# A change to a kernel

A Trainium2 kernel in raw Bass. Each change is traced through the code before it is run; then its result is given, and at the end why.

## The inputs

From the reference program:

~~~python
kernel_name = 'mk_sandwich_d1_jaxref_r8_f96c2a'
~~~

The reference program's inputs, by name, type and shape:

~~~text
L0_attn_x: float32 [1, 2048, 128]
L0_attn_Wq: float32 [128, 128]
L0_attn_bq: float32 [128]
L0_attn_Wk: float32 [128, 128]
L0_attn_bk: float32 [128]
L0_attn_Wv: float32 [128, 128]
L0_attn_bv: float32 [128]
L0_attn_Wo: float32 [128, 128]
L0_attn_bo: float32 [128]
L0_ffn_w1_w: float32 [512, 128]
L0_ffn_w1_s: float32 [512]
L0_ffn_w2_w: float32 [512, 128]
L0_ffn_w2_s: float32 [512]
L0_ffn_h1_w: float32 [512, 512]
L0_ffn_h1_s: float32 [512]
L0_ffn_h2_w: float32 [512, 512]
L0_ffn_h2_s: float32 [512]
L0_ffn_w3_w: float32 [128, 512]
L0_ffn_w3_s: float32 [128]
~~~

## The kernel

This version passes the check below. Parts that the changes do not touch are left out, as marked.

~~~python
import numpy as np
import concourse.bass as bass
from concourse import mybir
from contextlib import ExitStack
T = 2048
C = 128
H = 16
D = C // H
P = 128
HG = 4
G = H // HG
CH = 512
NC = T // CH
TPC = CH // P
F = 512
FT = F // P
PARTS = 3
KR = PARTS * PARTS * D
VW = D + 1
EPS = 1e-5
LOWEST = -3.0e38
ROPE_BASE = 10000.0
COLS = NC * HG * CH
STEPS = sum(TPC * (c + 1) for c in range(NC))
FIRST_STEP = [sum(TPC * (b + 1) for b in range(c)) for c in range(NC)]
# ... lines 26 to 50 stand in the diff
        t[engine] = start + cost
# ... lines 52 to 83 stand in the diff
            dve_due.remove(due)
            dve_task(due[1], due[0])
    if in_loop:
        for c in range(CUT_CHUNK):
# ... lines 88 to 133 stand in the diff
            if not dve_due:
                break
            due = min(dve_due)
            dve_due.remove(due)
            dve_task(due[1], due[0])
            continue
        start, _, kind, item = min(found, key=lambda f: (max(f[0], t["pe"]), f[1]))
        if dve_due and min(dve_due)[0] < start and start > t["pe"]:
            t["pe"] = max(t["pe"], min(dve_due)[0])
            dve_catch_up(t["pe"])
# ... lines 144 to 209 stand in the diff
    ALU, ACT, AX = mybir.AluOpType, mybir.ActivationFunctionType, mybir.AxisListType
    parts_dram = nc.dram_tensor("parts_dram", [2, NC, PARTS, D, H * CH], bf16, kind="Internal").ap()
    ctx = ExitStack()
    with ctx:
        def sb(name, shape, dt=f32):
            return ctx.enter_context(nc.sbuf_tensor(name, shape, dt))
        def sem(name):
            return ctx.enter_context(nc.semaphore(name))
        QA = sb("QA", [P, COLS], bf16)
        KM = sb("KM", [P, COLS], bf16)
        KE = sb("KE", [P, COLS], bf16)
        PR = sb("PR", [P, RING, HG, CH])
        VA = sb("VA", [P, G, T // P, HG, VW])
        VG = sb("VG", [P, T // P, HG, VW])
        X = sb("X", [P, T // P, C])
# ... lines 225 to 229 left out
        pieces3 = sb("pieces3", [P, TPC, PARTS, 2 * C], bf16)
        piecesT = sb("piecesT", [P, 2 * PARTS, CH], bf16)
# ... lines 232 to 238 left out
        identb = sb("identb", [P, P], bf16)
        mask = sb("mask", [P, CH])
        rope = sb("rope", [P, T // P, 2, 2, D // 2])
        junk = sb("junk", [P, 4, CH], bf16)
        mpart = sb("mpart", [P, HG * TPC, NC])
        mx = sb("mx", [P, HG * TPC])
        mres = sb("mres", [P, HG * TPC])
        mneg = sb("mneg", [P, P], bf16)
# ... lines 247 to 259 left out
        def tile2(at):
            return work[:, at:at + TPC * 2 * C].rearrange("p (j n) -> p j n", j=TPC)
        qk, ra, rb, qr, qres = (tile2(n * TPC * 2 * C) for n in range(5))
        w12 = work[:, 0:2 * F].rearrange("p (a n) -> p a n", a=2)
        h1 = work[:, 2 * F:2 * F + FT * F].rearrange("p (k n) -> p k n", k=FT)
        h2 = work[:, 2 * F + FT * F:2 * F + 2 * FT * F].rearrange("p (k n) -> p k n", k=FT)
# ... lines 266 to 272 stand in the diff
        xn_turned, xt_ready, qkv_ready = sem("xn_turned"), sem("xt_ready"), sem("qkv_ready")
        qk_ready, ra_ready, qr_ready = sem("qk_ready"), sem("ra_ready"), sem("qr_ready")
        hi_ready, res_ready, mid_ready = sem("hi_ready"), sem("res_ready"), sem("mid_ready")
        lo_ready, pt_turned, pt_copied = sem("lo_ready"), sem("pt_turned"), sem("pt_copied")
        pt_stored = sem("pt_stored")
        nh_ready = sem("nh_ready")
        q_loaded = [sem(f"q_loaded{c}") for c in range(NC)]
        km_loaded = [sem(f"km_loaded{c}") for c in range(NC)]
        ke_loaded = [sem(f"ke_loaded{c}") for c in range(NC)]
# ... lines 282 to 288 stand in the diff
        o_copied, o_turned = sem("o_copied"), sem("o_turned")
        at_ready, a_turned, aT_ready = sem("at_ready"), sem("a_turned"), sem("aT_ready")
        proj_ready, proj_used = sem("proj_ready"), sem("proj_used")
        x2n_ready, x2n_turned = sem("x2n_ready"), sem("x2n_turned")
        x2t_ready = sem("x2t_ready")
        mlp_loaded = sem("mlp_loaded")
        up_ready, silu_done, up_used = sem("up_ready"), sem("silu_done"), sem("up_used")
        g1_in, g1_done, g2_in, g2_done = sem("g1_in"), sem("g1_done"), sem("g2_in"), sem("g2_done")
        y_ready, y_used, o_ready, o_stored = sem("y_ready"), sem("y_used"), sem("o_ready"), sem("o_stored")
        vstep = sem("vstep")
        alone = sem("alone")
# ... lines 300 to 302 left out
        def _(sp):
            for s in from_base:
                sp.sem_inc(s, BASE)
            sp.dma_start(X[:, :, :], x_in.rearrange("(t p) f -> p t f", p=P)).then_inc(x_loaded, 16)
            sp.dma_start(ident[:, :], ident_in).then_inc(w_loaded, 16)
            sp.dma_start(wqkv[:, :], wqkv_in).then_inc(w_loaded, 16)
            sp.dma_start(bqkv[:, :], bqkv_in.broadcast_to([P, 3 * C])).then_inc(w_loaded, 16)
            sp.dma_start(rope[:, :, :, :, :].rearrange("p t a b f -> p (t a b f)"), rope_in).then_inc(w_loaded, 16)
            sp.dma_start(mask[:, :], mask_in).then_inc(c_loaded, 16)
            sp.dma_start(wo[:, :], wo_in).then_inc(c_loaded, 16)
            sp.dma_start(bo[:, :], bo_in.broadcast_to([P, C])).then_inc(c_loaded, 16)
            sp.dma_start(s3[:, :], s3_in.broadcast_to([P, C])).then_inc(c_loaded, 16)
            sp.dma_start(scales[:, :, :].rearrange("p a m -> p (a m)"), scales_in).then_inc(c_loaded, 16)
            sp.dma_start(KE[KR:KR + PARTS, :], ones_in).then_inc(ones_loaded, 16)
            def load_q(g, c):
                for a in range(PARTS):
                    q = parts_dram[0, c, a, :, bass.ds(g * HG * CH, HG * CH)]
                    sp.dma_start(QA[a * PARTS * D:(a + 1) * PARTS * D, c * HG * CH:(c + 1) * HG * CH],
                                 q.unsqueeze(0).broadcast_to([PARTS, D, HG * CH])).then_inc(q_loaded[c], 16)
            def load_k(dst, loaded, g, c):
                for a in range(PARTS):
# ... lines 324 to 331 stand in the diff
            for c in range(NC):
                sp.wait_ge(pt_copied, TPC * (c + 1) + BASE)
                for i in range(2 * PARTS):
                    sp.dma_start(parts_dram[i // PARTS, c, i % PARTS].rearrange("d (h s) -> h d s", h=H),
                                 piecesT[:, i, :]).then_inc(pt_stored, 16)
                sp.wait_ge(pt_stored, 96 * (c + 1) + BASE)
                load_q(0, c)
                load_k(KM, km_loaded, 0, c)
                load_k(KE, ke_loaded, 0, c)
            sp.dma_start(w12[:, :, :].rearrange("p a n -> p (a n)"), w12_in).then_inc(mlp_loaded, 16)
            sp.dma_start(h1, h1_in.rearrange("(k p) n -> p k n", p=P)).then_inc(mlp_loaded, 16)
            sp.dma_start(h2, h2_in.rearrange("(k p) n -> p k n", p=P)).then_inc(mlp_loaded, 16)
            sp.dma_start(w3, w3_in.rearrange("(k p) n -> p k n", p=P)).then_inc(mlp_loaded, 16)
# ... lines 345 to 351 stand in the diff
                        load_q(g + dg, c)
                    elif kind == "ke":
                        sp.wait_ge(st_ready, 2 * (STEPS * (g + dg - 1) + FIRST_STEP[NC - 1] + TPC * (c + 1)))
# ... lines 355 to 361 stand in the diff
            with sp.Fori(0, G - 1) as g:
                stretch(g, LOOP["sp"])
            stretch(G - 1, [item for item in END["sp"] if item[0] == "neg"])
            with sp.Fori(0, NC) as c:
                sp.wait_ge(o_ready, c + 1)
                sp.dma_start(out_dram[bass.ds(c * CH, CH), :].rearrange("(j p) f -> p j f", p=P),
                             ob[:, :, :]).then_inc(o_stored, 16)
            sp.wait_ge(o_stored, 16 * NC + BASE)
        @block.tensor
        def _(pe):
            pe.wait_ge(w_loaded, 64)
            pe.wait_ge(idb_ready, 1)
            with pe.Fori(0, NC) as c:
                pe.wait_ge(xn_ready, c + 1)
                for j in range(TPC):
                    last = nc.tensor.transpose(PS[:, MAXB, j * P:(j + 1) * P], XN[:, j, :], ident[:, :])
                last.then_inc(xn_turned, 1)
                pe.wait_ge(xt_ready, c + 1)
                for j in range(TPC):
                    pe.wait_ge(qk_ready, TPC * c + BASE)
                    nc.tensor.matmul(PS[:, j, 0:3 * C], XT[:, j * P:(j + 1) * P], wqkv[:, :],
                                     start=True, stop=True).then_inc(qkv_ready, 1)
                for j in range(TPC):
                    pe.wait_ge(lo_ready, TPC * c + j + 1 + BASE)
                    if j >= 2:
# ... lines 387 to 428 stand in the diff
                            pe.wait_ge(negs_loaded[c], 16 * (grp + 1) + BASE)
                            pe.wait_ge(ke_loaded[c], 48 * (grp + 1))
                            if c == 0:
                                pe.wait_ge(ones_loaded, 16)
                        n = 2 * (FIRST_STEP[c] + kt) + h // 2
                        if h % 2 == 0 and not (isinstance(grp, int) and grp == 0 and n < 2):
                            pe.wait_ge(exp_done, 2 * STEPS * grp + n - 1)
                        k0 = (kt // TPC * HG + h) * CH + kt % TPC * P
                        q0 = (c * HG + h) * CH + off
                        last = nc.tensor.matmul(PS[:, h, off:CH], KE[0:KR + PARTS, k0:k0 + P],
                                                QA[0:KR + PARTS, q0:q0 + CH - off], start=True, stop=True)
# ... lines 440 to 446 stand in the diff
                        else:
                            pe.wait_ge(exp_done, 2 * (STEPS * grp + step + 1))
                        if kt == 0 and c == 0:
# ... lines 450 to 479 stand in the diff
                                                    wo[:, :], start=True, stop=True)
# ... lines 481 to 495 stand in the diff
                for m in range(FT):
                    if m >= 2:
                        pe.wait_ge(up_used, FT * c + m - 1 + BASE)
                    else:
                        pe.wait_ge(g2_done, FT * c + BASE)
                    for a in range(2):
                        last = nc.tensor.matmul(PS[:, 2 * (m % 2) + a, :], w12[:, a, m * P:(m + 1) * P],
# ... lines 503 to 505 left out
                for k in range(FT):
                    pe.wait_ge(up_used, FT * c + k + 1 + BASE)
                    for m in range(FT):
                        last = nc.tensor.matmul(PS[:, 4 + m, :], h1[:, k, m * P:(m + 1) * P], hA[:, k, :],
# ... lines 510 to 512 left out
                for k in range(FT):
                    pe.wait_ge(g1_done, FT * c + k + 1)
                    for m in range(FT):
                        last = nc.tensor.matmul(PS[:, m, :], h2[:, k, m * P:(m + 1) * P], hB[:, k, :],
# ... lines 517 to 519 left out
                for k in range(FT):
                    pe.wait_ge(g2_done, FT * c + k + 1 + BASE)
                    for j in range(TPC):
                        last = nc.tensor.matmul(PS[:, 4 + j, 0:C], hC[:, k, j * P:(j + 1) * P], w3[:, k, :],
# ... lines 524 to 526 left out
        def _(act):
            with act.Fori(0, NC) as c:
                act.wait_ge(xn_turned, c + 1 + BASE)
                act.wait_ge(qkv_ready, TPC * c + BASE)
                nc.scalar.activation(XT[:, :], PS[:, MAXB, :], ACT.Copy).then_inc(xt_ready, 1)
# ... lines 532 to 534 left out
                    nc.scalar.activation(pieces3[:, j, 0, :], qr[:, j, :], ACT.Copy).then_inc(hi_ready, 1)
                for j in range(TPC):
                    act.wait_ge(res_ready, TPC * c + j + 1)
                    nc.scalar.activation(pieces3[:, j, 1, :], qres[:, j, :], ACT.Copy).then_inc(mid_ready, 1)
# ... lines 539 to 545 stand in the diff
                for item in items:
                    c, grp = item[2], g + item[1]
                    if item[0] == "exp":
                        _, _, _, kt, off, pr = item
                        step = FIRST_STEP[c] + kt
                        if pr == 0 and not (isinstance(grp, int) and grp == 0 and step < RING):
                            act.wait_ge(pv_done, STEPS * grp + step - RING + 1)
                        act.wait_ge(st_ready, 2 * (STEPS * grp + step) + pr + 1)
                        nc.scalar.activation(PR[:, step % RING, 2 * pr:2 * pr + 2, off:CH],
                                             PS[:, 2 * pr:2 * pr + 2, off:CH], ACT.Exp).then_inc(exp_done, 1)
                    else:
                        act.wait_ge(pv_done, STEPS * grp + FIRST_STEP[c] + TPC * (c + 1))
                        if not (isinstance(grp, int) and grp == 0 and c == 0):
                            act.wait_ge(o_turned, NC * grp + c)
                        nc.scalar.activation(OT[:, :], PS[:, OB, :], ACT.Copy).then_inc(o_copied, 1)
            stretch(0, START["act"])
            with act.Fori(0, G - 1) as g:
                stretch(g, LOOP["act"])
            stretch(G - 1, END["act"])
            with act.Fori(0, NC) as c:
                for m in range(FT):
# ... lines 567 to 571 left out
                    nc.scalar.activation(silu[:, m % 2, :], PS[:, 2 * (m % 2), :], ACT.Silu,
                                         scale=scales[:, 0, m:m + 1]).then_inc(silu_done, 1)
                for m in range(FT):
                    act.wait_ge(g1_in, FT * c + m + 1)
                    nc.scalar.activation(hB[:, m, :], PS[:, 4 + m, :], ACT.Gelu,
                                         scale=scales[:, 2, m:m + 1]).then_inc(g1_done, 1)
                for m in range(FT):
                    act.wait_ge(g2_in, FT * c + m + 1)
                    nc.scalar.activation(hC[:, m, :], PS[:, m, :], ACT.Gelu,
                                         scale=scales[:, 3, m:m + 1]).then_inc(g2_done, 1)
        @block.gpsimd
        def _(pool):
# ... lines 584 to 602 left out
            def stretch(g, items):
                for item in items:
                    c, grp = item[2], g + item[1]
                    if item[0] == "rsqrt":
                        rsqrt(NC + 2 * c + item[3] + 1)
                    else:
                        _, _, _, kt, off = item
                        step = FIRST_STEP[c] + kt
                        pool.wait_ge(exp_done, 2 * (STEPS * grp + step + 1))
                        pool.sem_inc(alone, 1)
                        diag = PR[:, step % RING, :, off:off + P]
                        nc.gpsimd.affine_select(out=diag, in_=diag, compare_op=ALU.is_ge, fill=0.0, base=0,
                                                pattern=[[0, HG], [1, P]],
                                                channel_multiplier=-1).then_inc(masked, 1)
            stretch(0, START["pool"])
            with pool.Fori(0, G - 1) as g:
                stretch(g, LOOP["pool"])
            stretch(G - 1, END["pool"])
# ... lines 621 to 623 left out
        def _(dve):
# ... lines 625 to 629 left out
            def norm_stats(src, n):
# ... lines 631 to 633 left out
                dve.sem_inc(alone, 1)
# ... lines 635 to 642 left out
            nc.vector.memset(VA[:, :, :, :, D:VW].rearrange("p g t h v -> p (g t h) v"), 1.0)
            dve.wait_ge(w_loaded, 64)
            nc.vector.tensor_copy(identb[:, :], ident[:, :]).then_inc(idb_ready, 1)
            dve.wait_ge(x_loaded, 16)
            LINKS_P = 2 + TPC
            with dve.Fori(0, NC) as c:
                base[0], count[0] = LINKS_P * c, 0
                norm_stats(lambda j: X[:, bass.ds(TPC * c + j, 1), :].rearrange("p t f -> p (t f)"), c + 1)
                dve.wait_ge(xn_turned, c + BASE)
                for j in range(TPC):
                    last = normed(XN[:, j, :], X[:, bass.ds(TPC * c + j, 1), :].rearrange("p t f -> p (t f)"), j)
                last.then_inc(xn_ready, 1)
                for j in range(TPC):
                    dve.wait_ge(qkv_ready, TPC * c + j + 1 + BASE)
                    v = VA[:, :, bass.ds(TPC * c + j, 1), :, 0:D].rearrange("p g t h d -> p g (t h) d")
                    nc.vector.tensor_tensor(v, PS[:, j, 2 * C:3 * C].rearrange("p (g h d) -> p g h d", g=G, d=D),
                                            bqkv[:, 2 * C:3 * C].rearrange("p (g h d) -> p g h d", g=G, d=D), ALU.add)
                    nc.vector.tensor_tensor(qk[:, j, :], PS[:, j, 0:2 * C], bqkv[:, 0:2 * C],
# ... lines 661 to 678 left out
            nc.vector.memset(mneg[:, :], 0.0)
            dve.wait_ge(c_loaded, 80)
            dve.wait_ge(pt_copied, NC * TPC + BASE)
            nc.vector.memset(PS[:, OB, :], 0.0).then_inc(o_clear, 1)
            def stretch(g, items, links):
                base[0], count[0] = links, 0
                for item in items:
                    kind, c = item[0], item[2]
# ... lines 687 to 706 stand in the diff
                        link(nc.vector.scalar_tensor_tensor(out=mres[:, :], in0=mx[:, :], scalar=-1.0, in1=hi,
                                                            op0=ALU.mult, op1=ALU.subtract))
# ... lines 709 to 724 stand in the diff
                        nc.vector.tensor_tensor(dst.rearrange("p j (h d) -> p j h d", d=D), o[:, :, :, 0:D],
                                                r.broadcast_to([P, TPC, HG, D]), ALU.mult).then_inc(at_ready, 1)
                    elif kind == "a_copy":
                        dve.wait_ge(a_turned, c + 1)
                        nc.vector.tensor_copy(aT[:, :], PS[:, MISC, :]).then_inc(aT_ready, 1)
                    elif kind == "ln":
                        dve.wait_ge(proj_ready, c + 1)
                        y = PS[:, MISC, :].rearrange("p (j f) -> p j f", j=TPC)
                        bias = bo[:, :].unsqueeze(1).broadcast_to([P, TPC, C])
                        nc.vector.tensor_tensor(yb[:, :, :], y, bias, ALU.add).then_inc(proj_used, 1)
                        dve.wait_ge(proj_used, c + 1)
# ... lines 736 to 741 left out
                        xc = X[:, TPC * c:TPC * (c + 1), :]
                        link(nc.vector.tensor_tensor(xc, xc, yn[:, :, :], ALU.add))
                        norm_stats(lambda j: X[:, TPC * c + j, :], NC + 2 * c + 2)
                        for j in range(TPC):
                            last = normed(yn[:, j, :], X[:, TPC * c + j, :], j)
                        last.then_inc(x2n_ready, 1)
                    elif kind == "x_copy":
                        dve.wait_ge(x2n_turned, c + 1)
                        nc.vector.tensor_copy(X2T[:, c * CH:(c + 1) * CH], PS[:, MISC, :]).then_inc(x2t_ready, 1)
            def copy_values(grp):
                if not (isinstance(grp, int) and grp == 0):
                    dve.wait_ge(pv_done, STEPS * grp)
                vg = VA[:, bass.ds(grp, 1), :, :, :].rearrange("p g t h v -> p (g t h v)")
                nc.vector.tensor_copy(VG[:, :, :, :].rearrange("p t h v -> p (t h v)"), vg).then_inc(vg_ready, 1)
            def links_in(items):
                return sum({"neg_split": 4, "o_norm": 1}.get(item[0], 0) for item in items)
            copy_values(0)
            before, per = LINKS_P * NC + links_in(START["dve"]), links_in(LOOP["dve"])
            stretch(0, START["dve"], LINKS_P * NC)
            with dve.Fori(0, G - 1) as g:
                stretch(g, LOOP["dve"], before + per * g)
            stretch(G - 1, END["dve"], before + per * (G - 1))
            start = base[0] + count[0]
            LINKS_M = 3
            with dve.Fori(0, NC) as c:
                base[0], count[0] = start + LINKS_M * c, 0
                for m in range(FT):
                    dve.wait_ge(silu_done, FT * c + m + 1)
                    nc.vector.scalar_tensor_tensor(out=hA[:, m, :], in0=PS[:, 2 * (m % 2) + 1, :],
# ... lines 771 to 773 left out
                nc.vector.tensor_tensor(yb[:, :, :], PS[:, 4:8, 0:C],
# ... lines 775 to 782 left out
                nc.vector.tensor_tensor(ob[:, :, :], X[:, bass.ds(TPC * c, TPC), :], yn[:, :, :],
# ... lines 784 to 791 left out
def kernel(L0_attn_x, L0_attn_Wq, L0_attn_bq, L0_attn_Wk, L0_attn_bk, L0_attn_Wv, L0_attn_bv, L0_attn_Wo,
# ... lines 793 to 802 left out
    arrays = {
# ... lines 804 to 818 left out
        "ones": np.ones((PARTS, COLS), ml_dtypes.bfloat16),
    }
    nc = bacc.Bacc("TRN2", target_bir_lowering=False, num_devices=1)
    args = [nc.dram_tensor(f"in_{n}", a.shape, mybir.dt.from_np(a.dtype), kind="ExternalInput").ap()
# ... lines 823 to 827 left out
~~~

## The check

Each version is built for the chip and then run in the instruction-level simulator with its race detector on. The run must end, and the outputs must be finite and agree with the reference within bounds. A version can fail by a data race, a semaphore race, a deadlock, NaN or inf, wrong values, a read of memory that it has not written, or a refusal by the build. The simulator fills memory that was never written with NaN and refuses most reads of bytes that still belong to an earlier tile. The race detector takes semaphore waits and drains, with what follows from them, as order. Queue order serves between TensorE's matmuls and transposes, except in the row-tile case below; on another engine it does not order a compute instruction's write after an earlier compute instruction's read, whatever the distance. It also counts as data races, when nothing orders them, two engines on one PSUM bank and 32-partition quadrant, reads included; two matmuls from different row tiles of one tiling mode into one bank and quadrant; and two Pool instructions in which different Q7 cores both read or both write the same 16 partitions, the cores being counted from each operand's start partition. A wait on an engine's compute instruction covers its earlier compute instructions. Most reads of SBUF or PSUM bytes last written under another tensor's name are refused, padding included.

## Change 1, to the kernel above

~~~diff
--- before.py
+++ after.py
@@ -26,25 +26,42 @@
 FIRST_PIECE = [sum(HG * TPC * (b + 1) for b in range(c)) for c in range(NC)]
 PIECES = sum(HG * TPC * (c + 1) for c in range(NC))
 RING = 4
+NEG_AT = 2
+RINGED = PIECES + NC
+MAXBANKS = 3
 BASE = 1
-CUT_CHUNK, CUT_PIECE = 2, FIRST_PIECE[3] + 28
+CUT_CHUNK = 2
 LAG = 2
-PACE = 4
+PACE = 0
 def steps_of(dg, chunks):
     return [(dg, c, kt, max(0, kt - TPC * c) * P) for c in chunks for kt in range(TPC * (c + 1))]
-def pieces_of(dg, first, last):
-    every = [(dg, c, h, qt, kc) for c in range(NC) for kc in range(c + 1) for h in range(HG)
-             for qt in range(TPC)]
-    return every[first:last]
-def order(carried, steps, pieces, mlp_input=False):
+def piece_at(c, kc, h, qt):
+    n = (kc * HG + h) * TPC + qt
+    return FIRST_PIECE[c] + c + n + (1 if n >= NEG_AT else 0)
+def neg_at(c):
+    return FIRST_PIECE[c + 1] + c + 1 + NEG_AT if c < NC - 1 else RINGED
+def passed_before(grp, at):
+    if isinstance(grp, int) and grp == 0 and at <= NEG_AT:
+        return at
+    return RINGED * grp + at - 1
+CUT_AT = piece_at(NC - 1, 1, HG // 2, 2)
+def passages(dg, first, last):
+    every = {piece_at(c, kc, h, qt): (dg, c, h, qt, kc) for c in range(NC) for kc in range(c + 1)
+             for h in range(HG) for qt in range(TPC)}
+    every.update({neg_at(c): (dg, c) for c in range(NC - 1)})
+    every[NEG_AT] = (dg - 1, NC - 1)
+    return [every[n] for n in range(first, min(last, RINGED))]
+def order(carried, steps, ring, mlp_input=False):
     steps, in_loop = carried + steps, steps[-1][0] == 1
     pv_steps = steps if mlp_input else steps[:-LAG]
-    hop, width = 0.2, lambda p: CH if p[4] < p[1] else (p[3] + 1) * P
+    hop = 0.19
     lists = {"pe": [], "act": [], "dve": [], "pool": [], "sp": []}
     t = {"pe": 0.0, "act": 0.0, "dve": 0.0}
     small, dve_due, sp_due = [], [], []
-    exp_end, pv_end, piece_end, loaded = {n: 0.0 for n in range(2 * len(carried))}, {}, [], {}
-    state = {"st": HG * len(carried), "pv": 0, "half": 0, "piece": 0, "o_free": 0.0, "vg": 0.0, "misc": 0.0, "rows": None}
+    exp_end, pv_end, used = {n: 0.0 for n in range(2 * len(carried))}, {}, []
+    loaded, negated = {}, {}
+    st, pv, at = HG * len(carried), 0, 0
+    free = {"o": None if carried else 0.0, "vg": 0.0, "rows": 0.0}
     finished = [(0.0, c) for c in range(CUT_CHUNK - 1)] if mlp_input else []
     def on(engine, item, ready, cost):
         start = max(t[engine], ready)
@@ -52,32 +69,21 @@
         lists[engine].append(item)
         return t[engine]
     def dve_task(item, ready):
-        kind, dg, c = item[0], item[1], item[2]
-        cost = {"neg_copy": 0.2, "o_norm": 0.5, "vg": 0.4, "a_copy": 0.6, "ln": 4.5, "x_copy": 0.6}[kind]
+        kind, dg, c = item
+        cost = {"o_norm": 0.5, "vg": 0.4, "a_copy": 0.6, "ln": 4.5, "x_copy": 0.6}[kind]
         end = on("dve", item, ready, cost)
         if kind == "vg":
-            state["vg"] = end + hop
-            return
-        state["misc"] = end + hop
-        if kind == "neg_copy":
-            loaded["neg", dg, c] = end + 2.5
-            sp_due.append((end, ("neg", dg, c)))
-        elif kind == "o_norm" and mlp_input:
+            free["vg"] = end + hop
+        elif kind == "o_norm":
+            free["o"] = end + hop
             finished.append((end + hop, c))
-            next_rows()
         elif kind == "a_copy":
             small.append((end + hop, ("a_proj", dg, c)))
         elif kind == "ln":
             lists["pool"] += [("rsqrt", dg, c, n) for n in range(2)]
             small.append((end + hop, ("x_turn", dg, c)))
         elif kind == "x_copy":
-            state["rows"] = None
-            next_rows()
-    def next_rows():
-        if state["rows"] is None and finished:
-            ready, c = finished.pop(0)
-            state["rows"] = c
-            small.append((ready, ("a_turn", 0, c)))
+            free["rows"] = end + hop
     def dve_catch_up(now):
         while dve_due and min(dve_due)[0] <= max(now, t["dve"]):
             due = min(dve_due)
@@ -88,46 +94,50 @@
             sp_due.append((0.0, ("q", 1, c)))
             loaded["q", 1, c] = 3.0 * (c + 1)
         for c in range(NC):
-            if FIRST_PIECE[NC - 1] + HG * TPC * (c + 1) <= CUT_PIECE:
+            if piece_at(NC - 1, c, HG - 1, TPC - 1) < CUT_AT:
                 sp_due.append((0.0, ("km", 1, c)))
                 loaded["km", 1, c] = 9.0
-    next_rows()
     while True:
         dve_catch_up(t["pe"])
+        if mlp_input and finished and free["rows"] is not None and at == len(ring):
+            ready, c = finished.pop(0)
+            small.append((max(ready, free["rows"], used[-1] + hop), ("a_turn", 0, c)))
+            free["rows"] = None
         found = []
-        if small and state["misc"] is not None:
+        if small:
             ready, item = min(small)
-            found.append((max(ready, state["misc"]), 0, "small", item))
-        if state["piece"] < len(pieces):
-            n = state["piece"]
-            p = pieces[n]
-            ready = piece_end[n - 2] + hop if n >= 2 else 0.0
-            ready = max(ready, loaded.get(("q", p[0], p[1]), 0.0), loaded.get(("km", p[0], p[4]), 0.0))
-            ahead = n - (state["st"] - HG * len(carried))
-            hungry = t["dve"] < t["pe"] + 0.7
-            rank = 1 if (hungry and ahead < PACE) or ahead < -PACE else 4
-            found.append((ready, rank, "piece", p))
-        if state["st"] < HG * len(steps):
-            i, h = divmod(state["st"], HG)
-            if i < state["pv"] + RING:
+            found.append((ready, 0, "small", item))
+        if at < len(ring):
+            ready = used[at - MAXBANKS] + hop if at >= MAXBANKS else 0.0
+            if len(ring[at]) == 2:
+                found.append((max(ready, negated.get(ring[at], 0.0)), 1, "neg_turn", ring[at]))
+            else:
+                dg, c, h, qt, kc = ring[at]
+                ready = max(ready, loaded.get(("q", dg, c), 0.0), loaded.get(("km", dg, kc), 0.0))
+                ahead = at - (st - HG * len(carried))
+                waiting = sum(u > t["pe"] for u in used[-MAXBANKS:])
+                rank = 1 if (waiting < 2 and ahead < PACE) or ahead < PACE - 4 else 4
+                found.append((ready, rank, "piece", ring[at]))
+        if st < HG * len(steps):
+            i, h = divmod(st, HG)
+            if i < pv + RING:
                 s = steps[i]
-                ready = exp_end[state["st"] // 2 - 2] + hop if state["st"] >= HG else 0.0
+                ready = exp_end[st // 2 - 2] + hop if st >= HG else 0.0
                 if s[2] == 0:
                     ready = max(ready, loaded.get(("neg", s[0], s[1]), 0.0), loaded.get(("ke", s[0], s[1]), 0.0))
-                    if ("neg", s[0], s[1]) not in loaded and any(p[:2] == s[:2] for p in pieces):
+                    if ("neg", s[0], s[1]) not in loaded and any(p[:2] == s[:2] for p in ring):
                         ready = None
                 if ready is not None:
                     found.append((ready, 2 if t["act"] < t["pe"] + 1.2 else 3.5, "st", (s, h)))
-        if state["pv"] < len(pv_steps) and 2 * state["pv"] + 1 in exp_end:
-            i = state["pv"]
-            s = pv_steps[i]
-            ready = exp_end[2 * i + 1] + hop + (1.3 if s[2] >= TPC * s[1] else 0.0)
+        if pv < len(pv_steps) and 2 * pv + 1 in exp_end:
+            s = pv_steps[pv]
+            ready = exp_end[2 * pv + 1] + hop + (1.3 if s[2] >= TPC * s[1] else 0.0)
             if s[2] == 0:
                 first = s[1] == 0
-                if state["o_free"] is None or (first and state["vg"] is None):
+                if free["o"] is None or (first and free["vg"] is None):
                     ready = None
                 else:
-                    ready = max(ready, state["o_free"], state["vg"] if first else 0.0)
+                    ready = max(ready, free["o"], free["vg"] if first else 0.0)
             if ready is not None:
                 found.append((ready, 3, "pv", s))
         if not found:
@@ -144,66 +154,66 @@
             continue
         if kind == "small":
             small.remove(min(small))
-            end = on("pe", item, start, 0.25 if item[0] == "neg_turn" else 0.9)
-            state["misc"] = None
-            follow = {"neg_turn": "neg_copy", "o_turn": "o_norm", "a_turn": "a_copy", "a_proj": "ln",
-                      "x_turn": "x_copy"}[item[0]]
+            end = on("pe", item, start, 0.45)
+            follow = {"o_turn": "o_norm", "a_turn": "a_copy", "a_proj": "ln", "x_turn": "x_copy"}[item[0]]
             dve_due.append((end + hop, (follow,) + item[1:]))
+        elif kind == "neg_turn":
+            at += 1
+            end = on("pe", ("neg_turn",) + item, start, 0.06)
+            used.append(on("dve", ("neg_copy",) + item, end + hop, 0.13))
+            loaded[("neg",) + item] = used[-1] + 2.5
+            sp_due.append((used[-1], ("neg",) + item))
         elif kind == "piece":
-            end = on("pe", ("piece",) + item, start, 0.003 + 0.213 * width(item) / CH)
-            state["piece"] += 1
-            piece_end.append(on("dve", ("piece",) + item, end + hop, 0.07 + 0.00104 * width(item)))
-            if in_loop and item[:4] == (0, NC - 1, HG - 1, TPC - 1):
-                sp_due.append((end, ("km", item[0] + 1, item[4])))
-                loaded["km", item[0] + 1, item[4]] = end + 3.0
-            if item[2:] == (HG - 1, TPC - 1, item[1]):
-                done = on("dve", ("neg_split",) + item[:2], 0.0, 0.8)
-                small.append((done + hop, ("neg_turn",) + item[:2]))
+            dg, c, h, qt, kc = item
+            at += 1
+            width = CH if kc < c else (qt + 1) * P
+            end = on("pe", ("piece",) + item, start, 0.003 + 0.213 * width / CH)
+            used.append(on("dve", ("piece",) + item, end + hop, 0.07 + 0.00104 * width))
+            if (h, qt) == (HG - 1, TPC - 1):
+                if kc == c:
+                    negated[dg, c] = on("dve", ("neg_split", dg, c), 0.0, 0.8) + hop
+                if in_loop and dg == 0 and c == NC - 1:
+                    sp_due.append((end, ("km", 1, kc)))
+                    loaded["km", 1, kc] = end + 3.0
         elif kind == "st":
             s, h = item
-            n = state["st"] // 2
+            n = st // 2
             cols = CH - s[3]
             end = on("pe", ("st",) + s + (h,), start, 0.003 + 0.213 * cols / CH)
-            state["st"] += 1
+            st += 1
             if h % 2 == 1:
-                i = n // 2
-                slot_free = pv_end[i - RING] + hop if i >= RING else 0.0
+                slot_free = pv_end[n // 2 - RING] + hop if n // 2 >= RING else 0.0
                 exp_end[n] = on("act", ("exp",) + s + (h // 2,), max(end + hop, slot_free), 0.05 + 0.00167 * cols)
             if h == HG - 1:
-                if s[2] >= TPC * s[1]:
+                dg, c, kt, _ = s
+                if kt >= TPC * c:
                     lists["pool"].append(("mask",) + s)
-                if s[2] == TPC * (s[1] + 1) - 1 and s[1] >= CUT_CHUNK:
-                    sp_due.append((end, ("q", s[0] + 1, s[1])))
-                    loaded["q", s[0] + 1, s[1]] = end + 3.0
-                if s[1] == NC - 1 and s[2] % TPC == TPC - 1:
-                    sp_due.append((end, ("ke", s[0] + 1, s[2] // TPC)))
-                    loaded["ke", s[0] + 1, s[2] // TPC] = end + 3.0
+                if kt == TPC * (c + 1) - 1 and c >= CUT_CHUNK:
+                    sp_due.append((end, ("q", dg + 1, c)))
+                    loaded["q", dg + 1, c] = end + 3.0
+                if c == NC - 1 and kt % TPC == TPC - 1:
+                    sp_due.append((end, ("ke", dg + 1, kt // TPC)))
+                    loaded["ke", dg + 1, kt // TPC] = end + 3.0
         else:
-            i, half = state["pv"], state["half"]
-            first, last = item[3], CH
-            if item[2] > 0 and first < CH // 2:
-                first, last = (first, CH // 2) if half == 0 else (CH // 2, CH)
-            end = on("pe", ("pv",) + item + (first, last), start, 0.06 + 0.00167 * (last - first))
-            if last < CH:
-                state["half"] = 1
-                continue
-            pv_end[i] = end
-            state["half"] = 0
-            state["pv"] += 1
-            if item[2] == TPC * (item[1] + 1) - 1:
-                done = on("act", ("o_copy",) + item[:2], pv_end[i] + hop, 0.5)
-                state["o_free"] = done + hop
-                small.append((done + hop, ("o_turn",) + item[:2]))
-                if item[1] == NC - 1 and not mlp_input:
-                    state["vg"] = None
-                    dve_due.append((pv_end[i] + hop, ("vg", item[0] + 1, 0)))
+            dg, c, kt, off = item
+            pv_end[pv] = on("pe", ("pv",) + item, start, 0.06 + 0.00167 * (CH - off))
+            if kt == 0:
+                free["o"] = None
+            if kt == TPC * (c + 1) - 1:
+                done = on("act", ("o_copy", dg, c), pv_end[pv] + hop, 0.5)
+                small.append((done + hop, ("o_turn", dg, c)))
+                if c == NC - 1 and not mlp_input:
+                    free["vg"] = None
+                    dve_due.append((pv_end[pv] + hop, ("vg", dg + 1, 0)))
+            pv += 1
     lists["sp"] = [item for _, item in sorted(sp_due)]
     return lists
 FIRST_HALF = steps_of(0, range(CUT_CHUNK))
-START = order([], FIRST_HALF, pieces_of(0, 0, CUT_PIECE))
+START = order([], FIRST_HALF, [e for e in passages(0, 0, CUT_AT) if e[0] == 0])
 LOOP = order(FIRST_HALF[-LAG:], steps_of(0, range(CUT_CHUNK, NC)) + steps_of(1, range(CUT_CHUNK)),
-             pieces_of(0, CUT_PIECE, PIECES) + pieces_of(1, 0, CUT_PIECE))
-END = order(FIRST_HALF[-LAG:], steps_of(0, range(CUT_CHUNK, NC)), pieces_of(0, CUT_PIECE, PIECES), True)
+             passages(0, CUT_AT, RINGED) + passages(1, 0, CUT_AT))
+END = order(FIRST_HALF[-LAG:], steps_of(0, range(CUT_CHUNK, NC)), passages(0, CUT_AT, RINGED)
+            + [(0, NC - 1)], True)
 def attention_mlp_kernel(nc, x_in, wqkv_in, bqkv_in, wo_in, bo_in, w12_in, h1_in, h2_in, w3_in,
                          scales_in, s3_in, ident_in, mask_in, rope_in, ones_in, out_dram):
     f32, bf16 = mybir.dt.float32, mybir.dt.bfloat16
@@ -266,7 +276,7 @@
         w3 = work[:, 2 * F + 2 * FT * F:].rearrange("p (k n) -> p k n", k=FT)
         hA, hB, hC = PR[:, 0], PR[:, 1], PR[:, 2]
         PS = ctx.enter_context(nc.psum_tensor("PS", [P, 8, CH], f32))
-        MAXB, OB, MISC = 4, 6, 7
+        MAXB, OB, MISC = 4, 7, 6
         x_loaded, w_loaded, c_loaded = sem("x_loaded"), sem("w_loaded"), sem("c_loaded")
         idb_ready = sem("idb_ready")
         var_ready, rstd_ready, xn_ready = sem("var_ready"), sem("rstd_ready"), sem("xn_ready")
@@ -282,7 +292,7 @@
         negs_loaded = [sem(f"negs_loaded{c}") for c in range(NC)]
         ones_loaded = sem("ones_loaded")
         ps_ready, ps_used = sem("piece_ready"), sem("piece_used")
-        neg_ready, neg_turned, neg_rows = sem("neg_ready"), sem("neg_turned"), sem("neg_rows")
+        neg_ready = sem("neg_ready")
         o_clear = sem("o_clear")
         st_ready, exp_done, masked = sem("scores_ready"), sem("exp_done"), sem("masked")
         vg_ready, pv_done = sem("vg_ready"), sem("pv_done")
@@ -324,8 +334,9 @@
                     k = parts_dram[1, c, :, :, bass.ds(g * HG * CH, HG * CH)]
                     sp.dma_start(dst[a * PARTS * D:(a + 1) * PARTS * D, c * HG * CH:(c + 1) * HG * CH],
                                  k).then_inc(loaded[c], 16)
-            def load_negs(c, n):
-                sp.wait_ge(neg_rows, n)
+            def load_negs(g, c):
+                sp.wait_ge(ps_used, passed_before(g, neg_at(c)) + 1)
+                sp.sem_inc(alone, 1)
                 rows = QA[KR:KR + PARTS, c * HG * CH:(c + 1) * HG * CH]
                 sp.dma_start(rows.rearrange("p (a s) -> p a s", s=P),
                              mT[0:PARTS * HG * TPC, c, :]).then_inc(negs_loaded[c], 16)
@@ -345,7 +356,7 @@
             def stretch(g, items):
                 for kind, dg, c in items:
                     if kind == "neg":
-                        load_negs(c, NC * (g + dg) + c + 1)
+                        load_negs(g + dg, c)
                     elif kind == "q":
                         sp.wait_ge(st_ready, 2 * (STEPS * (g + dg - 1) + FIRST_STEP[c] + TPC * (c + 1)))
                         sp.sem_inc(alone, 1)
@@ -355,7 +366,8 @@
                         sp.sem_inc(alone, 1)
                         load_k(KE, ke_loaded, g + dg, c)
                     elif kind == "km":
-                        sp.wait_ge(ps_ready, PIECES * (g + dg - 1) + FIRST_PIECE[NC - 1] + HG * TPC * (c + 1))
+                        last = passed_before(g + dg - 1, piece_at(NC - 1, c, HG - 1, TPC - 1))
+                        sp.wait_ge(ps_ready, last + 1)
                         sp.sem_inc(alone, 1)
                         load_k(KM, km_loaded, g + dg, c)
             stretch(0, START["sp"])
@@ -387,42 +399,39 @@
                         pe.wait_ge(pt_copied, TPC * c + j - 1 + BASE)
                     else:
                         pe.wait_ge(pt_copied, TPC * c + BASE)
-                    bank = PS[:, OB + j % 2, :].bitcast(bf16)
+                    bank = PS[:, MISC + j % 2, :].bitcast(bf16)
                     for i in range(2 * PARTS):
                         a = i // PARTS
                         last = nc.tensor.transpose(bank[:, i * P:(i + 1) * P],
                                                    pieces3[:, j, i % PARTS, a * C:(a + 1) * C], identb[:, :])
                     last.then_inc(pt_turned, 1)
-            readers = []
-            def misc_free(reader):
-                for r in readers:
-                    pe.wait_ge(*r)
-                readers[:] = [reader]
-            def stretch(g, items, negs, outs):
-                readers[:] = [r for r in ((neg_rows, negs), (at_ready, outs)) if not (isinstance(r[1], int)
-                                                                                   and r[1] == 0)]
+            def ring_free(grp, at):
+                if at >= MAXBANKS:
+                    pe.wait_ge(ps_used, passed_before(grp, at - MAXBANKS) + 1)
+                elif not (isinstance(grp, int) and grp == 0):
+                    pe.wait_ge(ps_used, passed_before(grp, 0))
+            def stretch(g, items):
                 for item in items:
                     kind, c = item[0], item[2]
                     grp = g + item[1]
                     if kind == "piece":
                         _, _, _, h, qt, kc = item
-                        at = FIRST_PIECE[c] + (kc * HG + h) * TPC + qt
+                        at = piece_at(c, kc, h, qt)
                         if (h, qt, kc) == (0, 0, 0):
                             pe.wait_ge(q_loaded[c], 48 * (grp + 1))
                         if (h, qt, kc) == (0, 0, c):
                             pe.wait_ge(km_loaded[c], 48 * (grp + 1))
-                        if not (isinstance(grp, int) and grp == 0 and at < 2):
-                            pe.wait_ge(ps_used, PIECES * grp + at - 1)
+                        ring_free(grp, at)
                         width = CH if kc < c else (qt + 1) * P
                         q0, k0 = (c * HG + h) * CH + qt * P, (kc * HG + h) * CH
-                        nc.tensor.matmul(PS[:, MAXB + at % 2, 0:width], QA[0:KR, q0:q0 + P],
+                        nc.tensor.matmul(PS[:, MAXB + at % MAXBANKS, 0:width], QA[0:KR, q0:q0 + P],
                                          KM[0:KR, k0:k0 + width], start=True, stop=True).then_inc(ps_ready, 1)
                     elif kind == "neg_turn":
-                        n = NC * grp + c + 1
-                        pe.wait_ge(neg_ready, n)
-                        misc_free((neg_rows, n))
-                        nc.tensor.transpose(PS[:, MISC, :].bitcast(bf16)[:, 0:P], mneg[:, :],
-                                            identb[:, :]).then_inc(neg_turned, 1)
+                        pe.wait_ge(neg_ready, NC * grp + c + 1)
+                        ring_free(grp, neg_at(c))
+                        pe.sem_inc(alone, 1)
+                        nc.tensor.transpose(PS[:, MAXB + neg_at(c) % MAXBANKS, :].bitcast(bf16)[:, 0:P],
+                                            mneg[:, :], identb[:, :]).then_inc(ps_ready, 1)
                     elif kind == "st":
                         _, _, _, kt, off, h = item
                         if kt == 0 and h == 0:
@@ -440,7 +449,7 @@
                         if h % 2 == 1:
                             last.then_inc(st_ready, 1)
                     elif kind == "pv":
-                        _, _, _, kt, off, first, last_col = item
+                        _, _, _, kt, off = item
                         step = FIRST_STEP[c] + kt
                         if kt >= TPC * c:
                             pe.wait_ge(masked, NC * TPC * grp + TPC * c + kt - TPC * c + 1)
@@ -450,30 +459,30 @@
                             pe.wait_ge(vg_ready, grp + 1)
                             pe.wait_ge(o_clear, 1)
                         if kt == 0 and not (isinstance(grp, int) and grp == 0 and c == 0):
-                            pe.wait_ge(o_copied, NC * grp + c)
+                            pe.wait_ge(at_ready, NC * grp + c)
                         for h in range(HG):
-                            last = nc.tensor.matmul(PS[32 * h:32 * h + VW, OB, first:last_col], VG[:, kt, h, :],
-                                                    PR[:, step % RING, h, first:last_col], start=(kt == 0),
+                            last = nc.tensor.matmul(PS[32 * h:32 * h + VW, OB, off:CH], VG[:, kt, h, :],
+                                                    PR[:, step % RING, h, off:CH], start=(kt == 0),
                                                     stop=(kt == TPC * (c + 1) - 1))
-                        if last_col == CH:
-                            last.then_inc(pv_done, 1)
+                        last.then_inc(pv_done, 1)
                     elif kind == "o_turn":
                         pe.wait_ge(o_copied, NC * grp + c + 1)
-                        misc_free((at_ready, NC * grp + c + 1))
                         for j in range(TPC):
-                            last = nc.tensor.transpose(PS[:, MISC, j * P:(j + 1) * P],
+                            last = nc.tensor.transpose(PS[:, OB, j * P:(j + 1) * P],
                                                        OT[:, j * P:(j + 1) * P], ident[:, :])
                         last.then_inc(o_turned, 1)
                     elif kind == "a_turn":
                         pe.wait_ge(at_ready, NC * (G - 1) + c + 1)
-                        misc_free((aT_ready, c + 1))
+                        if c == 0:
+                            pe.wait_ge(ps_used, passed_before(G - 1, RINGED) + 1)
+                        else:
+                            pe.wait_ge(x2t_ready, c)
                         for j in range(TPC):
                             last = nc.tensor.transpose(PS[:, MISC, j * P:(j + 1) * P],
                                                        AT[:, TPC * c + j, :], ident[:, :])
                         last.then_inc(a_turned, 1)
                     elif kind == "a_proj":
                         pe.wait_ge(aT_ready, c + 1)
-                        misc_free((proj_used, c + 1))
                         pe.wait_ge(c_loaded, 80)
                         for j in range(TPC):
                             last = nc.tensor.matmul(PS[:, MISC, j * P:(j + 1) * P], aT[:, j * P:(j + 1) * P],
@@ -481,15 +490,13 @@
                         last.then_inc(proj_ready, 1)
                     elif kind == "x_turn":
                         pe.wait_ge(x2n_ready, c + 1)
-                        misc_free((x2t_ready, c + 1))
                         for j in range(TPC):
                             last = nc.tensor.transpose(PS[:, MISC, j * P:(j + 1) * P], yn[:, j, :], ident[:, :])
                         last.then_inc(x2n_turned, 1)
-            negs, outs = (sum(i[0] == k for i in START["pe"]) for k in ("neg_turn", "o_turn"))
-            stretch(0, START["pe"], 0, 0)
+            stretch(0, START["pe"])
             with pe.Fori(0, G - 1) as g:
-                stretch(g, LOOP["pe"], NC * g + negs, NC * g + outs)
-            stretch(G - 1, END["pe"], NC * (G - 1) + negs, NC * (G - 1) + outs)
+                stretch(g, LOOP["pe"])
+            stretch(G - 1, END["pe"])
             pe.wait_ge(mlp_loaded, 64)
             pe.wait_ge(x2t_ready, NC)
             with pe.Fori(0, NC) as c:
@@ -539,7 +546,7 @@
                 act.wait_ge(pt_stored, 96 * c + BASE)
                 for j in range(TPC):
                     act.wait_ge(pt_turned, TPC * c + j + 1 + BASE)
-                    bank = PS[:, OB + j % 2, :].bitcast(bf16)[:, 0:2 * PARTS * P]
+                    bank = PS[:, MISC + j % 2, :].bitcast(bf16)[:, 0:2 * PARTS * P]
                     nc.scalar.activation(piecesT[:, :, j * P:(j + 1) * P],
                                          bank.rearrange("p (i s) -> p i s", s=P), ACT.Copy).then_inc(pt_copied, 1)
             def stretch(g, items):
@@ -687,20 +694,20 @@
                     grp = g + item[1]
                     if kind == "piece":
                         _, _, _, h, qt, kc = item
-                        at = FIRST_PIECE[c] + (kc * HG + h) * TPC + qt
+                        at = piece_at(c, kc, h, qt)
                         row = h * TPC + qt
-                        dve.wait_ge(ps_ready, PIECES * grp + at + 1)
+                        dve.wait_ge(ps_ready, passed_before(grp, at) + 1)
                         if kc < c:
-                            nc.vector.tensor_reduce(mpart[:, row, kc:kc + 1], PS[:, MAXB + at % 2, :], AX.X,
+                            nc.vector.tensor_reduce(mpart[:, row, kc:kc + 1], PS[:, MAXB + at % MAXBANKS, :], AX.X,
                                                     ALU.max).then_inc(ps_used, 1)
                         else:
                             dve.sem_inc(alone, 1)
                             width = (qt + 1) * P
-                            nc.vector.tensor_tensor_reduce(junk[:, qt, 0:width], PS[:, MAXB + at % 2, 0:width],
+                            nc.vector.tensor_tensor_reduce(junk[:, qt, 0:width], PS[:, MAXB + at % MAXBANKS, 0:width],
                                                            mask[:, CH - width:CH], 1.0, LOWEST, ALU.add, ALU.max,
                                                            mpart[:, row, kc:kc + 1]).then_inc(ps_used, 1)
                     elif kind == "neg_split":
-                        dve.wait_ge(ps_used, PIECES * grp + FIRST_PIECE[c] + HG * TPC * (c + 1))
+                        dve.wait_ge(ps_used, passed_before(grp, piece_at(c, c, HG - 1, TPC - 1)) + 1)
                         hi, mid, lo = (mneg[:, a * HG * TPC:(a + 1) * HG * TPC] for a in range(PARTS))
                         link(nc.vector.tensor_reduce(mx[:, :], mpart[:, :, 0:c + 1], AX.X, ALU.max))
                         link(nc.vector.tensor_scalar(hi, mx[:, :], -1.0, None, ALU.mult))
@@ -709,16 +716,17 @@
                         link(nc.vector.tensor_copy(mid, mres[:, :]))
                         nc.vector.tensor_tensor(lo, mres[:, :], mid, ALU.subtract).then_inc(neg_ready, 1)
                     elif kind == "neg_copy":
-                        dve.wait_ge(neg_turned, NC * grp + c + 1)
+                        at = neg_at(c)
+                        dve.wait_ge(ps_ready, passed_before(grp, at) + 1)
                         dve.wait_ge(negs_loaded[c], 16 * grp + BASE)
                         nc.vector.tensor_copy(mT[0:PARTS * HG * TPC, c, :],
-                                              PS[0:PARTS * HG * TPC, MISC, :].bitcast(bf16)[:, 0:P]
-                                              ).then_inc(neg_rows, 1)
+                                              PS[0:PARTS * HG * TPC, MAXB + at % MAXBANKS, :].bitcast(bf16)[:, 0:P]
+                                              ).then_inc(ps_used, 1)
                     elif kind == "vg":
                         copy_values(grp)
                     elif kind == "o_norm":
                         dve.wait_ge(o_turned, NC * grp + c + 1)
-                        o = PS[:, MISC, :].rearrange("p (j h v) -> p j h v", j=TPC, h=HG)
+                        o = PS[:, OB, :].rearrange("p (j h v) -> p j h v", j=TPC, h=HG)
                         r = rec[:, :].rearrange("p (j h v) -> p j h v", j=TPC, h=HG)
                         link(nc.vector.reciprocal(r, o[:, :, :, D:VW]))
                         dst = AT[:, TPC * c:TPC * (c + 1), bass.ds(grp * HG * D, HG * D)]
~~~

### Trace

1. The diff by hunk.
- Constants: adds NEG_AT=2, RINGED=PIECES+NC, MAXBANKS=3; PACE becomes 0; CUT_PIECE goes.
- Helpers: piece_at, neg_at, passed_before, CUT_AT and passages.
- order(): one ring list holds pieces and negative-max transposes; free["o"], free["vg"], free["rows"] replace state; the halved pv goes.
- START, LOOP and END are built from passages.
- PSUM: MISC 7 to 6, OB 6 to 7; the ring uses banks 4, 5, 6.
- Semaphores neg_turned and neg_rows are removed; ps_ready and ps_used count both kinds of passage.
- SP: load_negs(g, c) waits on ps_used; km waits on ps_ready through passed_before.
- PE: ring_free replaces misc_free; neg_turn goes into the ring bank; pv waits on at_ready; o_turn writes OB; a_turn gets new waits.
- ACT: reads pieces from MISC + j % 2.
- DVE: piece, neg_split, neg_copy and o_norm take new counts and banks.

2. Numbers. HG*TPC=16, so FIRST_PIECE = 0, 16, 48, 96 and PIECES = 160. RINGED = 164. piece_at for chunk 0 gives n=0 at 0, n=1 at 1, n=2 at 3 and n=15 at 16. Chunk 1 starts at 17, 18, then 20. neg_at(0) = 16+1+2 = 19, neg_at(1) = 48+2+2 = 52, neg_at(2) = 96+3+2 = 101. Chunk 3 has 99, 100, then 102, up to 163. The holes agree with neg_at for chunks 0 to 2.

3. START counts. Position 2 belongs to (-1, 3) and is filtered by `if e[0] == 0`. For group 0, passed_before(0, 3) = 2, equal to the two real passages before it, and passed_before(0, 19) = 18: positions 0 to 18 less one. Exact. A full group 0 therefore has 163 passages.

4. Ring reuse in START: does piece 3 (bank 4) wait for piece 0? ring_free waits for ps_used >= passed_before(0, 0)+1 = 1. Piece 4 in bank 5 waits for 2. Piece 5 in bank 6 waits for passed_before(0, 2)+1 = 3, the use of piece 3, which is already issued. No cycle arises.

5. Can that first write of bank 6 meet ACT's last pt copies, which now read banks 6 and 7? PE waits only for earlier copies, but ps_used comes from DVE, and DVE ran `dve.wait_ge(pt_copied, NC * TPC + BASE)` before any piece. That covers bank 6. Bank 7 is covered by o_clear, behind the same wait.

6. OB reuse. o_turn waits for o_copied of its chunk before overwriting bank 7, and o_norm reads after o_turned. The next kt=0 pv waits for `at_ready, NC * grp + c`, incremented by the last DVE read of that chunk. kt=0 has off=0, so start=True covers all 512 columns. Rows outside the nine per quadrant now hold finite transposed data instead of zeros; o_norm takes only 0:D and D:VW of each 32, so they do not reach the result.

7. Group boundary for pieces. For grp=1, at=0 waits for ps_used >= 164-1 = 163, all of group 0. Position 1 takes bank 5 (last used by 163), under the same wait. Later, at=5 in bank 6 waits for passed_before(1, 2)+1 = 166. Thus the real passage at (1, 2) is expected to be number 166.

8. Which passage is (1, 2)? `every[NEG_AT] = (dg - 1, NC - 1)`, and LOOP holds passages(1, 0, CUT_AT), CUT_AT = 96+3+26+1 = 126. So LOOP issues positions ..., 163, piece (1,0), piece (1,1), then neg_turn of (0, 3). Their ps_ready counts are 163, 164, 165, 166.

9. What does neg_copy wait for? Its item is ("neg_copy", 0, 3), so grp = g and at = neg_at(3) = `RINGED` = 164. The wait is passed_before(0, 164)+1 = 163+1 = 164. That count is met by piece (1,0), two passages before the transpose. On trip g=1: transpose number 330, wait value 328. Same gap on every trip.

10. Does another wait close it? order() appends neg_copy to DVE at the moment neg_turn is appended to PE, after DVE's piece (1,1), whose wait is 165. Anything else earlier in the DVE list answers a PE item issued before neg_turn. `negs_loaded[c], 16 * grp + BASE` speaks of the previous group's DMA. neg_ready orders DVE's split before PE's transpose, the opposite direction. So the transpose's write of bank 4+164%3 = 6 and DVE's read of bank 6 are unordered. The Trainium skill says two engines on one PSUM bank and quadrant at once collide, and nothing in hardware arbitrates.

11. load_negs for (g, 3) waits for ps_used >= 164 too, met when DVE has used piece (1,0). neg_copy gives number 166. The DMA reading mT[:, 3] is thus unordered with DVE's write of mT as well, a second race from the same offset, and QA could receive unwritten or old rows.

12. Is the write side of neg_turn ordered? ring_free(0, 164) waits for passed_before(0, 161)+1 = 161; position 161 was the last in bank 6. Sound. No wait exceeds its real supply, so the short counts give no deadlock.

13. END. Here the ring is passages(0, 126, 164) + [(0, 3)], so the last transpose follows 163 directly; its true count in group G-1 is RINGED*grp+164, which neg_at gives exactly. a_turn's wait for passed_before(G-1, 164)+1 covers that neg_copy before bank 6 is reused. The value RINGED fits END and not LOOP.

14. km loads: ("km", 1, 0) waits for ps_ready at position 115, before the cut 126, so the load is available for piece (1,0). order() also finds loaded and negated keys for (0, 3). The build should finish its lists. The from_base list is left out; ps_ready and ps_used are waited on without BASE as before.

15. Weighing. START looks sound. In the first LOOP trip, chunk 3's neg_copy is released two passages early and reads bank 6 with nothing after the transpose, and the DMA of mT is released early as well. Both are missing orders on every schedule. Stale values or NaN could follow, but the race detector should speak first.

Verdict before the run: it fails with a data race (chance of passing: 4 in 100).

### Result

The version failed with a data race.

~~~text
PsumBankConflict: PSUM bank conflict (core 0): DVE READ(PS) and the earlier PE WRITE(PS) both use PSUM bank 6, partitions 0-31, and nothing orders them: the earlier instruction is PE instruction #480 and engine DVE is only synchronized with PE instructions through #471.
Prior Instruction I-1257 :  PE Matmult out=[dt.bfloat16@PS_set+6144:[[8192, 128], [1, 128]]] in=[dt.bfloat16@identb_set:[[128, 128], [1, 128]], dt.bfloat16@mneg_set:[[128, 128], [1, 128]]] start_tensor_calc=True stop_tensor_calc=True is_transpose=True tile_size=(128, 128) tile_position=(0, 0)  update:S[piece_ready]++1
Current Instruction I-4816 : DVE TensorCopy wait:S[negs_loaded3]>=R[DVE_tmp_4813] out=[dt.bfloat16@mT_set+384:[[512, 48], [1, 128]]] in=[dt.bfloat16@PS_set+6144:[[8192, 48], [1, 128]]]  update:S[piece_used]++1
~~~

## Trying a fix

Trace steps 9 and 11 found it. For chunk 3, `neg_at` gives 164, so DVE's bank 6 read waits for `piece_ready` 164, while I-1257 supplies 166. `load_negs` shares the count. LOOP needs `RINGED + NEG_AT`; END, bank choice and `ring_free` need 164, so only the two counts move.

~~~diff
--- before.py
+++ after.py
@@ -45,4 +45,8 @@
         return at
     return RINGED * grp + at - 1
+def turned_before(grp, c):
+    if c == NC - 1 and not (isinstance(grp, int) and grp == G - 1):
+        return passed_before(grp, RINGED + NEG_AT)
+    return passed_before(grp, neg_at(c))
 CUT_AT = piece_at(NC - 1, 1, HG // 2, 2)
 def passages(dg, first, last):
@@ -336,5 +340,5 @@
                                  k).then_inc(loaded[c], 16)
             def load_negs(g, c):
-                sp.wait_ge(ps_used, passed_before(g, neg_at(c)) + 1)
+                sp.wait_ge(ps_used, turned_before(g, c) + 1)
                 sp.sem_inc(alone, 1)
                 rows = QA[KR:KR + PARTS, c * HG * CH:(c + 1) * HG * CH]
@@ -718,5 +722,5 @@
                     elif kind == "neg_copy":
                         at = neg_at(c)
-                        dve.wait_ge(ps_ready, passed_before(grp, at) + 1)
+                        dve.wait_ge(ps_ready, turned_before(grp, c) + 1)
                         dve.wait_ge(negs_loaded[c], 16 * grp + BASE)
                         nc.vector.tensor_copy(mT[0:PARTS * HG * TPC, c, :],
~~~

In LOOP both waits become 164g + 166, exactly the transpose's and the copy's own numbers; END keeps 164 * 3 + 164. Bank 6 and the row DMA are then ordered. The larger counts follow the lists' own order, in which DVE and SP come after the transpose and the copy, so no deadlock is expected. The remaining risk is another fault in the rearranged banks or in left-out lines that the first race hid. Chance of passing: 85 in 100.

The patched version passed the check.

The pass confirms that the two counts together close the reported fault and that nothing it hid fails in the simulator; the patched version was not run on a chip. This is a cure: it adds only the missing order and gives up no part of the shared ring. One correction, to "END, bank choice and `ring_free` need 164": with 166, `ring_free` would wait for 163, which covers position 161's use too.

## Why change 1 failed

The deciding rule is that two engines on one PSUM bank and quadrant need an order. It stands in the message and in the Trainium skill's page "PSUM — Partial Sum Buffer": the chip does not arbitrate, a collision raises an error and readers mostly get wrong data. Without a collision in time, DVE can still copy old bytes, so the missing order endangers a chip run too (not run). Before the change, the separate counts `neg_turned` and `neg_rows` protected the copy and the row load.

The trace in hindsight. Steps 8 to 10 decided it, and step 13 rightly kept END apart. The recount agrees, also for the second trip (330 against 328).

Step 11's second fault, the load of `mT` released early, is not named by the message, so no run tested it alone. The patched version mends it with the same count. Step 14 notes that `from_base` is left out; the finding does not rest on it.

To carry over. When events from two kinds of work are merged into one counted semaphore, list the real issue order across the loop boundary and compare each event's ordinal with the value of each wait meant to cover it, in the prologue, loop and epilogue separately. A smaller value is safe only where some other order covers the event. A value right for the epilogue can be short in the loop.
